# Head-attention stage: set-up of the three block-diagonal value buffers split between the Vector and GpSimd engines, with one pair of semaphores per buffer

A Trainium2 kernel in raw Bass, reviewed for correctness before it was run.

## The reference

~~~python
import numpy as np
import jax
import jax.numpy as jnp
def _softmax(x, axis=-1):
    return jax.nn.softmax(x, axis=axis)
def _gelu(x):
    return jax.nn.gelu(x, approximate=True)
def _silu(x):
    return jax.nn.silu(x)
def _sigmoid(x):
    return jax.nn.sigmoid(x)
def _layernorm(x, axis=-1, eps=1e-05):
    m = jnp.mean(x, axis=axis, keepdims=True)
    v = jnp.var(x, axis=axis, keepdims=True)
    return (x - m) / jnp.sqrt(v + eps)
def _scatter_add(tgt, idx, src, axis=0):
    return tgt.at[idx].add(src)
def _segment_sum(src, seg, n):
    return jax.ops.segment_sum(src, seg, n)
kernel_name = 'mk_adaln_d2_jaxref_r8_ddb0ee'
def setup_inputs(seed: int=0):
    np.random.seed(seed)
    _w = jnp.asarray
    def _L0_attn_setup():
        import jax, jax.numpy as jnp
        import numpy as np
        H, KV, HD, HID = (32, 8, 128, 512)
        THETA, FACTOR, HI_FF, LO_FF, ORIG_MAX = (500000.0, 8.0, 4.0, 1.0, 1024)
        def _llama3_inv_freq():
            inv = 1.0 / THETA ** (np.arange(0, HD, 2, dtype=np.float64) / HD)
            wavelen = 2.0 * np.pi / inv
            low_wl = ORIG_MAX / LO_FF
            high_wl = ORIG_MAX / HI_FF
            smooth = (ORIG_MAX / wavelen - LO_FF) / (HI_FF - LO_FF)
            scaled = np.where(wavelen > low_wl, inv / FACTOR, inv)
            mid = (wavelen <= low_wl) & (wavelen >= high_wl)
            scaled = np.where(mid, (1 - smooth) * inv / FACTOR + smooth * inv, scaled)
            return scaled.astype(np.float32)
        def _rope_cos_sin(T):
            inv = _llama3_inv_freq()
            pos = np.arange(T, dtype=np.float32)
            freqs = pos[:, None] * inv[None, :]
            emb = np.concatenate([freqs, freqs], axis=-1)
            return (jnp.asarray(np.cos(emb)), jnp.asarray(np.sin(emb)))
        def _rotate_half(x):
            x1, x2 = jnp.split(x, 2, axis=-1)
            return jnp.concatenate([-x2, x1], axis=-1)
        key = jax.random.key(seed)
        ks = jax.random.split(key, 5)
        s = 1.0 / np.sqrt(HID)
        return {'x': jax.random.normal(ks[0], (1, 256, HID), jnp.float32), 'wq': jax.random.normal(ks[1], (HID, H * HD), jnp.float32) * s, 'wk': jax.random.normal(ks[2], (HID, KV * HD), jnp.float32) * s, 'wv': jax.random.normal(ks[3], (HID, KV * HD), jnp.float32) * s, 'wo': jax.random.normal(ks[4], (H * HD, HID), jnp.float32) * s}
    _L0_attn_in = _L0_attn_setup()
    def _L0_ffn_setup():
        import jax, jax.numpy as jnp
        import numpy as np
        key = jax.random.key(seed)
        k1, k2 = jax.random.split(key)
        B, S, D_IN, D_OUT = (4, 256, 512, 512)
        input = jax.random.normal(k1, (B, S, D_IN), dtype=jnp.float32)
        bound = 1.0 / np.sqrt(D_IN)
        weight = jax.random.uniform(k2, (D_OUT, D_IN), dtype=jnp.float32, minval=-bound, maxval=bound)
        scale_param = jnp.ones((D_OUT,), dtype=jnp.float32)
        return {'input': input, 'weight': weight, 'scale_param': scale_param}
    _L0_ffn_in = _L0_ffn_setup()
    _L0_c = _w((lambda *s: np.random.randn(*s).astype(np.float32) * 0.05)(4, 512))
    _L0_wmod = _w((lambda *s: np.random.randn(*s).astype(np.float32) * 0.05)(512, 6 * 512) * 512 ** (-0.5))
    def _L1_attn_setup():
        import jax, jax.numpy as jnp
        import numpy as np
        HIDDEN = 512
        NUM_HEADS = 32
        HEAD_DIM = HIDDEN // NUM_HEADS
        THRESH = 0.001
        key = jax.random.key(seed)
        ks = jax.random.split(key, 9)
        w_std = 0.02
        x = jax.random.normal(ks[0], (4, 512, HIDDEN), dtype=jnp.float32)
        Wq = jax.random.normal(ks[1], (HIDDEN, HIDDEN), dtype=jnp.float32) * w_std
        bq = jax.random.normal(ks[2], (HIDDEN,), dtype=jnp.float32) * w_std
        Wk = jax.random.normal(ks[3], (HIDDEN, HIDDEN), dtype=jnp.float32) * w_std
        bk = jax.random.normal(ks[4], (HIDDEN,), dtype=jnp.float32) * w_std
        Wv = jax.random.normal(ks[5], (HIDDEN, HIDDEN), dtype=jnp.float32) * w_std
        bv = jax.random.normal(ks[6], (HIDDEN,), dtype=jnp.float32) * w_std
        Wo = jax.random.normal(ks[7], (HIDDEN, HIDDEN), dtype=jnp.float32) * w_std
        bo = jax.random.normal(ks[8], (HIDDEN,), dtype=jnp.float32) * w_std
        return {'x': x, 'Wq': Wq, 'bq': bq, 'Wk': Wk, 'bk': bk, 'Wv': Wv, 'bv': bv, 'Wo': Wo, 'bo': bo}
    _L1_attn_in = _L1_attn_setup()
    def _L1_ffn_setup():
        import jax, jax.numpy as jnp
        import numpy as np
        R = 16
        LORA_ALPHA = 16
        SCALING = LORA_ALPHA / R
        key = jax.random.key(seed)
        kx, kr, ka = jax.random.split(key, 3)
        B, S, D, DO, E = (4, 256, 512, 512, 8)
        x = jax.random.normal(kx, (B, S, D), dtype=jnp.float32)
        bound_r = 1.0 / np.sqrt(D)
        route_w = jax.random.uniform(kr, (E, D), jnp.float32, -bound_r, bound_r)
        bound_a = 1.0 / np.sqrt(D)
        A = jax.random.uniform(ka, (E, R, D), jnp.float32, -bound_a, bound_a)
        kb = jax.random.fold_in(key, 7)
        Bw = jax.random.normal(kb, (E, DO, R), dtype=jnp.float32) * 0.02
        return {'x': x, 'route_w': route_w, 'A': A, 'Bw': Bw}
    _L1_ffn_in = _L1_ffn_setup()
    _L1_c = _w((lambda *s: np.random.randn(*s).astype(np.float32) * 0.05)(4, 512))
    _L1_wmod = _w((lambda *s: np.random.randn(*s).astype(np.float32) * 0.05)(512, 6 * 512) * 512 ** (-0.5))
    _d = {'L0_attn_x': _L0_attn_in['x'], 'L0_attn_wq': _L0_attn_in['wq'], 'L0_attn_wk': _L0_attn_in['wk'], 'L0_attn_wv': _L0_attn_in['wv'], 'L0_attn_wo': _L0_attn_in['wo'], 'L0_ffn_weight': _L0_ffn_in['weight'], 'L0_ffn_scale_param': _L0_ffn_in['scale_param'], 'L0_c': _L0_c, 'L0_wmod': _L0_wmod, 'L1_attn_Wq': _L1_attn_in['Wq'], 'L1_attn_bq': _L1_attn_in['bq'], 'L1_attn_Wk': _L1_attn_in['Wk'], 'L1_attn_bk': _L1_attn_in['bk'], 'L1_attn_Wv': _L1_attn_in['Wv'], 'L1_attn_bv': _L1_attn_in['bv'], 'L1_attn_Wo': _L1_attn_in['Wo'], 'L1_attn_bo': _L1_attn_in['bo'], 'L1_ffn_route_w': _L1_ffn_in['route_w'], 'L1_ffn_A': _L1_ffn_in['A'], 'L1_ffn_Bw': _L1_ffn_in['Bw'], 'L1_c': _L1_c, 'L1_wmod': _L1_wmod}
    _x0 = _d['L0_attn_x']
    _d['L0_attn_x'] = jax.random.normal(jax.random.fold_in(jax.random.key(seed), 1), (4, 512, 512), dtype=_x0.dtype)
    del _x0
    return _d
def reference(L0_attn_x, L0_attn_wq, L0_attn_wk, L0_attn_wv, L0_attn_wo, L0_ffn_weight, L0_ffn_scale_param, L0_c, L0_wmod, L1_attn_Wq, L1_attn_bq, L1_attn_Wk, L1_attn_bk, L1_attn_Wv, L1_attn_bv, L1_attn_Wo, L1_attn_bo, L1_ffn_route_w, L1_ffn_A, L1_ffn_Bw, L1_c, L1_wmod):
    def _L0_attn_ref(x, wq, wk, wv, wo):
        import jax, jax.numpy as jnp
        import numpy as np
        H, KV, HD, HID = (32, 8, 128, 512)
        THETA, FACTOR, HI_FF, LO_FF, ORIG_MAX = (500000.0, 8.0, 4.0, 1.0, 1024)
        def _llama3_inv_freq():
            inv = 1.0 / THETA ** (np.arange(0, HD, 2, dtype=np.float64) / HD)
            wavelen = 2.0 * np.pi / inv
            low_wl = ORIG_MAX / LO_FF
            high_wl = ORIG_MAX / HI_FF
            smooth = (ORIG_MAX / wavelen - LO_FF) / (HI_FF - LO_FF)
            scaled = np.where(wavelen > low_wl, inv / FACTOR, inv)
            mid = (wavelen <= low_wl) & (wavelen >= high_wl)
            scaled = np.where(mid, (1 - smooth) * inv / FACTOR + smooth * inv, scaled)
            return scaled.astype(np.float32)
        def _rope_cos_sin(T):
            inv = _llama3_inv_freq()
            pos = np.arange(T, dtype=np.float32)
            freqs = pos[:, None] * inv[None, :]
            emb = np.concatenate([freqs, freqs], axis=-1)
            return (jnp.asarray(np.cos(emb)), jnp.asarray(np.sin(emb)))
        def _rotate_half(x):
            x1, x2 = jnp.split(x, 2, axis=-1)
            return jnp.concatenate([-x2, x1], axis=-1)
        B, T, _ = x.shape
        q = (x @ wq).reshape(B, T, H, HD).transpose(0, 2, 1, 3)
        k = (x @ wk).reshape(B, T, KV, HD).transpose(0, 2, 1, 3)
        v = (x @ wv).reshape(B, T, KV, HD).transpose(0, 2, 1, 3)
        cos, sin = _rope_cos_sin(T)
        q = q * cos + _rotate_half(q) * sin
        k = k * cos + _rotate_half(k) * sin
        rep = H // KV
        k = jnp.repeat(k, rep, axis=1)
        v = jnp.repeat(v, rep, axis=1)
        scores = jnp.einsum('bhtd,bhsd->bhts', q, k) * (1.0 / np.sqrt(HD))
        mask = jnp.tril(jnp.ones((T, T), dtype=bool))
        scores = jnp.where(mask, scores, -jnp.inf)
        att = jax.nn.softmax(scores, axis=-1)
        out = jnp.einsum('bhts,bhsd->bhtd', att, v)
        out = out.transpose(0, 2, 1, 3).reshape(B, T, H * HD)
        return out @ wo
    def _L0_ffn_ref(input, weight, scale_param):
        import jax, jax.numpy as jnp
        import numpy as np
        row_scale = jnp.clip(jnp.mean(jnp.abs(weight), axis=1), 1e-08, None)
        binary_weight = jnp.sign(weight / row_scale[:, None])
        out = jnp.einsum('bsi,oi->bso', input, binary_weight)
        out = out * row_scale[None, None, :] * scale_param[None, None, :]
        return jnp.nan_to_num(out, nan=0.0, posinf=1000000.0, neginf=-1000000.0)
    def _L1_attn_ref(x, Wq, bq, Wk, bk, Wv, bv, Wo, bo):
        import jax, jax.numpy as jnp
        import numpy as np
        HIDDEN = 512
        NUM_HEADS = 32
        HEAD_DIM = HIDDEN // NUM_HEADS
        THRESH = 0.001
        B, S, Hd = x.shape
        H, D = (NUM_HEADS, HEAD_DIM)
        q = (x @ Wq.T + bq).reshape(B, S, H, D)
        k = (x @ Wk.T + bk).reshape(B, S, H, D)
        v = (x @ Wv.T + bv).reshape(B, S, H, D)
        inv_sqrt_d = np.float32(1.0 / np.sqrt(D))
        scores = jnp.einsum('bshd,bsgd->bshg', q, k) * inv_sqrt_d
        scores = jnp.where(scores > THRESH, scores, -jnp.inf)
        attn = jax.nn.softmax(scores, axis=-1)
        out = jnp.einsum('bshg,bsgd->bshd', attn, v).reshape(B, S, Hd)
        return out @ Wo.T + bo
    def _L1_ffn_ref(x, route_w, A, Bw):
        import jax, jax.numpy as jnp
        import numpy as np
        R = 16
        LORA_ALPHA = 16
        SCALING = LORA_ALPHA / R
        logits = jnp.einsum('bsd,ed->bse', x, route_w)
        topk_v, topk_idx = jax.lax.top_k(logits, 1)
        E = logits.shape[-1]
        route_weight = jax.nn.one_hot(topk_idx[..., 0], E, dtype=logits.dtype) * topk_v
        h = jnp.einsum('bsd,erd->bser', x, A)
        wh = route_weight[..., None] * h
        out = jnp.einsum('bser,eor->bso', wh, Bw) * SCALING
        return out
    x = L0_attn_x
    mod = (_silu(L0_c) @ L0_wmod).reshape(L0_c.shape[0], 6, 1, -1)
    sa, ca, ga, sb, cb, gb = (mod[:, 0], mod[:, 1], mod[:, 2], mod[:, 3], mod[:, 4], mod[:, 5])
    ga = (2 * (ga >= 0) - 1) * jnp.maximum(jnp.abs(ga), 0.25)
    gb = (2 * (gb >= 0) - 1) * jnp.maximum(jnp.abs(gb), 0.25)
    h = _layernorm(x, axis=-1) * (1 + ca) + sa
    x = x + ga * _L0_attn_ref(h, L0_attn_wq, L0_attn_wk, L0_attn_wv, L0_attn_wo)
    h = _layernorm(x, axis=-1) * (1 + cb) + sb
    x = x + gb * _L0_ffn_ref(h, L0_ffn_weight, L0_ffn_scale_param)
    mod = (_silu(L1_c) @ L1_wmod).reshape(L1_c.shape[0], 6, 1, -1)
    sa, ca, ga, sb, cb, gb = (mod[:, 0], mod[:, 1], mod[:, 2], mod[:, 3], mod[:, 4], mod[:, 5])
    ga = (2 * (ga >= 0) - 1) * jnp.maximum(jnp.abs(ga), 0.25)
    gb = (2 * (gb >= 0) - 1) * jnp.maximum(jnp.abs(gb), 0.25)
    h = _layernorm(x, axis=-1) * (1 + ca) + sa
    x = x + ga * _L1_attn_ref(h, L1_attn_Wq, L1_attn_bq, L1_attn_Wk, L1_attn_bk, L1_attn_Wv, L1_attn_bv, L1_attn_Wo, L1_attn_bo)
    h = _layernorm(x, axis=-1) * (1 + cb) + sb
    x = x + gb * _L1_ffn_ref(h, L1_ffn_route_w, L1_ffn_A, L1_ffn_Bw)
    return x
_drawn_inputs = setup_inputs
def setup_inputs(seed=0):
    import zlib
    import numpy as np
    out = dict(_drawn_inputs(seed))
    spreads = {'L0_ffn_scale_param': (1.0, 0.552)}
    factors = {'L1_attn_Wq': 5.976,
     'L1_attn_bq': 8.0,
     'L1_attn_Wk': 5.961,
     'L1_attn_bk': 8.0,
     'L1_attn_Wv': 4.326,
     'L1_attn_bv': 8.0,
     'L1_attn_Wo': 4.302,
     'L1_attn_bo': 8.0,
     'L1_ffn_route_w': 5.101,
     'L1_ffn_A': 4.473,
     'L1_ffn_Bw': 4.341,
     'L1_c': 2.974,
     'L1_wmod': 2.99}
    for name, (base, spread) in spreads.items():
        noise = np.random.default_rng([zlib.crc32(name.encode()), seed]).standard_normal(out[name].shape)
        drawn = base * np.exp(spread * noise) if base else spread * noise
        out[name] = jnp.asarray(drawn.astype(out[name].dtype))
    for name, factor in factors.items():
        out[name] = (out[name] * factor).astype(out[name].dtype)
    return out
~~~

## The kernel before

This version passed the check below.

Parts that the change does not touch are left out, as marked.

~~~python
from contextlib import ExitStack
import numpy as np
import concourse.bass as bass
from concourse import mybir
F32 = mybir.dt.float32
F32R = mybir.dt.float32r
BF16 = mybir.dt.bfloat16
I32 = mybir.dt.int32
ALU = mybir.AluOpType
ACT = mybir.ActivationFunctionType
AX = mybir.AxisListType
P = 128
B, T, D = 4, 512, 512
KT = D // P
HB = 2
NT = HB * T // P
TT = T // P
G, R0, HD = 8, 4, 128
H1, D1 = 32, 16
THRESH = 0.001
NE, R1 = 8, 16
EPS = 1e-5
MASKED = -1e30
MAGIC = 0x5F3759DF
LIMIT = 1000000.0
FIRST_SEM = 160
# ... lines 27 to 42 left out
class Stage:
# ... lines 44 to 47 left out
    def sb(self, name, shape, dt=F32):
        return self.ctx.enter_context(self.nc.sbuf_tensor(f"{self.name}_{name}", shape, dt))
    def ps(self, name, shape):
        return self.ctx.enter_context(self.nc.psum_tensor(f"{self.name}_{name}", shape, F32))
    def sem(self, name):
        s = self.ctx.enter_context(self.nc.semaphore(f"{self.name}_{name}", num=FIRST_SEM + len(self.sems)))
# ... lines 54 to 61 left out
def stage_modulation(nc, held, a):
    with Stage(nc, "mod") as st:
        consts = held.consts
        NCH = 6
# ... lines 66 to 88 left out
        COLS = [0, 1, 3, 4]
# ... lines 90 to 163 left out
class SignWeights:
    def __init__(self, ctx, nc, a):
        sb = lambda n, s, dt=F32: ctx.enter_context(nc.sbuf_tensor(n, s, dt))
# ... lines 167 to 173 left out
    def his(self, act):
        act.wait_ge(self.came, 32)
        for k in range(KT):
            self.nc.scalar.activation(self.sgn[:, k], self.wT[:, k], ACT.Sign).then_inc(self.signed, 1)
    def los(self, pool):
        pass
QKV_ORDER = (1, 0, 2)
class QkvWeights:
    def __init__(self, ctx, nc, a):
        sb = lambda n, s, dt=F32: ctx.enter_context(nc.sbuf_tensor(n, s, dt))
# ... lines 184 to 201 left out
    def lo_part(self, i, k):
        return self.nc.gpsimd.tensor_tensor(self.wl[:, i, k], self.raw[:, i, k], self.wh[:, i, k].bitcast(F32), ALU.subtract)
    def los(self, pool):
        for k in range(KT):
            pool.wait_ge(self.hi, k + 1)
            self.lo_part(QKV_ORDER[0], k).then_inc(self.lo, 1)
class LoraWeights:
    def __init__(self, ctx, nc, a):
        sb = lambda n, s, dt=F32: ctx.enter_context(nc.sbuf_tensor(n, s, dt))
# ... lines 211 to 225 left out
    def los(self, pool):
        NA = self.NA
        self.nc.gpsimd.memset(self.ah[:, :, NA:].bitcast(F32), 0.0).then_inc(self.padded, 1)
        self.nc.gpsimd.memset(self.al[:, :, NA:].bitcast(F32), 0.0).then_inc(self.padded, 1)
        pool.wait_ge(self.hi, 2)
        self.nc.gpsimd.tensor_tensor(self.al[:, :, 0:NA], self.rawA[:], self.ah[:, :, 0:NA].bitcast(F32), ALU.subtract).then_inc(self.lo, 1)
        self.nc.gpsimd.tensor_tensor(self.bl[:], self.rawB[:], self.bh[:].bitcast(F32), ALU.subtract).then_inc(self.lo, 1)
def load_gates(eng, held, a, which, half, sem):
    for b in range(HB):
        eng.dma_start(held.gate[:, b, :], a["gates"][which, bass.ds(half * HB + b, 1), :].to_broadcast([P, D])).then_inc(sem, 16)
    eng.wait_ge(sem, 16 * HB)
def stage_norm(nc, held, a, layer, which, half, residual=None, weights=None, ahead=None):
    with Stage(nc, f"ln{layer}{which}") as st:
# ... lines 239 to 259 left out
        NEWTON = 3
        with nc.Block() as block:
            @block.sync
            def _(sp):
# ... lines 264 to 268 left out
                if residual is None:
                    load_gates(sp, held, a, 0, half, gate_in)
            @block.gpsimd
            def _(pool):
                if residual is not None:
                    for j in range(NT):
                        if j % TT:
                            nc.gpsimd.tensor_tensor(y[:, j, :], y[:, j, :], gate[:, j // TT, :], ALU.mult).then_inc(gated, 1)
                if weights:
                    for n, (what, i) in enumerate(FIRST_PARTS):
                        pool.wait_ge(split_hi, n + 1)
                        weights.split_lo(what, i).then_inc(split_lo, 1)
                if ahead:
                    ahead.los(pool)
                for k in range(KT):
                    pool.wait_ge(act_hi, k + 1)
                    nc.gpsimd.tensor_tensor(hl[:, k, 0:T], hf[:, k, :], hh[:, k, 0:T].bitcast(F32), ALU.subtract).then_inc(pool_lo, 1)
                for k in range(2):
                    pool.wait_ge(dve_hi, k + 1)
                    nc.gpsimd.tensor_tensor(hl[:, k, T:2 * T], hf[:, KT + k, :], hh[:, k, T:2 * T].bitcast(F32),
                                            ALU.subtract).then_inc(pool_lo, 1)
            @block.vector
# ... lines 291 to 379 left out
class GroupWeights:
    def __init__(self, ctx, nc, a):
        sb = lambda n, s, dt=F32: ctx.enter_context(nc.sbuf_tensor(n, s, dt))
        QW = R0 * HD
# ... lines 384 to 388 left out
    def load_qkv(self, eng, sem, g):
        QW = R0 * HD
        eng.dma_start(self.raw_q[:], self.a["wq"][:, bass.ds(g * QW, QW)].rearrange("(k p) n -> p k n", p=P)).then_inc(sem, 16)
        eng.dma_start(self.raw_kv[:], self.a["wkv"][:, :, bass.ds(g * HD, HD)].rearrange("w (k p) n -> p w k n", p=P)).then_inc(sem, 16)
    def load_o(self, eng, sem, g):
        QW = R0 * HD
        eng.dma_start(self.raw_o[:], self.a["wo"][bass.ds(g * QW, QW), :].rearrange("(h p) n -> p h n", p=P)).then_inc(sem, 16)
    def parts(self, what, i):
        if what == "q":
# ... lines 398 to 405 left out
    def split_lo(self, what, i):
        raw, hi, lo = self.parts(what, i)
        return self.nc.gpsimd.tensor_tensor(lo, raw, hi.bitcast(F32), ALU.subtract)
FIRST_PARTS = [("kv", 0), ("q", 0), ("kv", 1), ("q", 1), ("q", 2), ("q", 3)]
GB = 8
UNITS = GB * HB
NH = UNITS * R0
KEYS_AT = [None] + [R0 * (u - 1) + (u > 1) for u in range(1, UNITS)]
VALUES_AT = [None] + [R0 * (u - 1) + 2 for u in range(1, UNITS)]
STEP_KINDS = [[(kind, at.index(n)) for kind, at in (("K", KEYS_AT), ("V", VALUES_AT)) if n in at]
              + [("Q", n + 2)] * (n + 2 < NH) for n in range(NH)]
STEP_KINDS[0].reverse()
PROJ = [("K", 0), ("Q", 0), ("V", 0), ("Q", 1)] + [p for step in STEP_KINDS for p in step]
STEP_PROJ = [[PROJ.index(p) for p in step] for step in STEP_KINDS]
ROPE = [e for e, (kind, _) in enumerate(PROJ) if kind != "V"]
S_AT = [(0, 0), (1, 0), (0, P), (2, 0)]
S_OF = [[0, 2], [1], [3]]
P_OFF = [P * i * (i + 1) // 2 for i in range(TT)]
NARROW = 192
PAD = NARROW - P
PT_OFF = [0, 4 * P, 8 * P + PAD, 7 * P + PAD]
PT_CHUNK = ((0, 4 * P), (4 * P, 3 * P), (7 * P + PAD, 3 * P))
PT_OF = (0, 1, 2, 2)
LARGEST = 3e38
# ... lines 430 to 444 left out
SPLITS = weight_splits()
SPLIT_LIST = [s for step in SPLITS for s in step]
def stage_groups(nc, held, a, wts, g):
    QS = HD ** -0.5
    with Stage(nc, "gqa") as st:
# ... lines 450 to 484 left out
        NTILES = NH // 2 * TT
# ... lines 486 to 493 left out
        with nc.Block() as block:
# ... lines 495 to 704 left out
            def _(dve):
# ... lines 706 to 800 left out
                for d in range(NTILES - TT, NTILES):
                    add(d)
            @block.gpsimd
            def _(pool):
                def rope(e):
                    kind, i = PROJ[e]
                    if kind == "V":
                        return
                    r = ROPE.index(e)
                    pool.wait_ge(rotated, 2 * r + 2)
                    nc.gpsimd.tensor_tensor(rot[r % 2][:], rot[r % 2][:], held.sinT, ALU.mult).then_inc(sined, 1)
                    pool.wait_ge(sined, r + 1)
                    pool.wait_ge(cosed, r + 1)
                    nc.gpsimd.tensor_tensor(full[r % 2][:], full[r % 2][:], rot[r % 2][:], ALU.add).then_inc(roped, 1)
                def rope_lo_part(e):
                    kind, i = PROJ[e]
                    if kind == "V":
                        return
                    r = ROPE.index(e)
                    pool.wait_ge(rope_hi, r + 1)
                    hi, lo = (kh[i % 2], kl[i % 2]) if kind == "K" else (qh[i % 2], ql[i % 2])
                    nc.gpsimd.tensor_tensor(lo[:], full[r % 2][:], hi[:].bitcast(F32), ALU.subtract).then_inc(rope_lo, 1)
                rope(0)
                rope(1)
# ... lines 825 to 829 left out
                for n in range(NH):
# ... lines 831 to 833 left out
                    for what, i, group, user in SPLITS[n]:
                        done += 1
                        pool.wait_ge(w_hi, done)
                        wts.split_lo(what, i).then_inc(w_lo, 1)
def stage_sign_ffn(nc, held, a, signs, half):
    with Stage(nc, "ffn0") as st:
# ... lines 840 to 848 left out
        with nc.Block() as block:
# ... lines 850 to 859 left out
                    mm.then_inc(full, 1)
            @block.vector
            def _(dve):
                def replace(j):
                    dve.wait_ge(marked, j + 1)
                    dve.wait_ge(zeroed, j + 1)
                    nc.vector.copy_predicated(z[:, j], wild[:, j], clip[:, j]).then_inc(put, 1)
                for j in range(NT):
                    dve.wait_ge(full, j + 1)
                    nc.vector.tensor_tensor(z[:, j], ps[j][:], rs[:], ALU.mult).then_inc(scaled, 1)
                    dve.wait_ge(scaled, j + 1)
                    nc.vector.tensor_tensor(same[:, j], z[:, j], z[:, j], ALU.is_equal).then_inc(equal, 1)
                    nc.vector.tensor_scalar(clip[:, j], z[:, j], LIMIT, -LIMIT, ALU.min, ALU.max).then_inc(clipped, 1)
                    nc.vector.tensor_scalar(wild[:, j], z[:, j], 0.0, 0.0, ALU.mult, ALU.not_equal).then_inc(marked, 1)
                    if j >= 2:
                        replace(j - 2)
                replace(NT - 2)
                replace(NT - 1)
            @block.gpsimd
            def _(pool):
                for j in range(NT):
                    pool.wait_ge(clipped, j + 1)
                    pool.wait_ge(equal, j + 1)
                    nc.gpsimd.tensor_tensor(clip[:, j], clip[:, j], same[:, j], ALU.mult).then_inc(zeroed, 1)
LO = 32
def stage_qkv(nc, held, a, ws):
    with Stage(nc, "qkv") as st:
        hh, hl = held.hh, held.hl
        wh, wl, bias, vbias = ws.wh, ws.wl, ws.bias, ws.vbias
        NB = 4
        flat = [st.sb(f"flat{i}", [P, T]) for i in range(NB)]
        rest = [st.sb(f"rest{i}", [P, T]) for i in range(NB)]
        ps = [st.ps(f"ps{i}", [P, T]) for i in range(8)]
        w_lo, b_scaled, full, left, turned = (st.sem(n) for n in ("w_lo", "b_scaled", "full", "left", "turned"))
        stored = [st.sem(f"stored{i}") for i in range(NB)]
        items = [(w, b, m) for w in QKV_ORDER for b in range(HB) for m in range(KT)]
        N = len(items)
        FIRST_V = 2 * HB * KT
        with nc.Block() as block:
            @block.sync
            def _(sp):
                for n, (w, b, m) in enumerate(items):
                    sp.wait_ge(turned, n + 1)
                    src = rest[n % NB]
                    if w == 2:
                        dst = a["vp"][b].rearrange("(t r) x -> r t x", r=KT)[m]
                        sp.dma_start(dst, src[:]).then_inc(stored[n % NB], 16)
                    else:
                        dst = a["kp" if w == 1 else "qp"][b, :, 4 * m:4 * m + 4].rearrange("j d l x -> (d l) j x")
                        sp.dma_start(dst, src[:].rearrange("p (j x) -> p j x", j=4)).then_inc(stored[n % NB], 16)
                for i in range(NB):
                    sp.wait_ge(stored[i], 16 * (N // NB))
            @block.tensor
            def _(pe):
                for n, (w, b, m) in enumerate(items):
                    if n >= 8:
                        if n - 8 < FIRST_V:
                            pe.wait_ge(left, n - 7)
                        else:
                            pe.wait_ge(turned, n - 7)
                    for k in range(KT):
                        if b == 0 and m == 0 and n:
                            pe.wait_ge(w_lo, (QKV_ORDER.index(w) - 1) * KT + k + 1)
                        if w == 2:
                            t = slice(b * T + m * P, b * T + (m + 1) * P)
                            for i, (hp, wp) in enumerate(((hh, wh), (hl, wh), (hh, wl))):
                                mm = pe.matmul(ps[n % 8][:], hp[:, k, t], wp[:, w, k, :],
                                               start=(k == 0 and i == 0), stop=(k == KT - 1 and i == 2))
                        else:
                            c = slice(m * P, (m + 1) * P)
                            for i, (wp, hp) in enumerate(((wh, hh), (wh, hl), (wl, hh))):
                                mm = pe.matmul(ps[n % 8][:], wp[:, w, k, c], hp[:, k, b * T:(b + 1) * T],
                                               start=(k == 0 and i == 0), stop=(k == KT - 1 and i == 2))
                    mm.then_inc(full, 1)
            @block.scalar
            def _(act):
                act.wait_ge(b_scaled, 1)
                for n, (w, b, m) in enumerate(items[:FIRST_V]):
                    act.wait_ge(full, n + 1)
                    if n >= NB:
                        act.wait_ge(turned, n - NB + 1)
                    nc.scalar.activation(flat[n % NB][:], ps[n % 8][:], ACT.Identity, bias=bias[:, w, m:m + 1],
                                         scale=D1 ** -0.5 if w == 0 else 1.0).then_inc(left, 1)
            @block.vector
            def _(dve):
                nc.vector.tensor_scalar(bias[:, 0], bias[:, 0], D1 ** -0.5, None, ALU.mult).then_inc(b_scaled, 1)
                for n in range(N):
                    if n >= NB:
                        dve.wait_ge(stored[n % NB], 16 * (n // NB))
                    if n < FIRST_V:
                        dve.wait_ge(left, n + 1)
                        nc.vector.transpose(rest[n % NB][:], flat[n % NB][:]).then_inc(turned, 1)
                    else:
                        dve.wait_ge(full, n + 1)
                        nc.vector.tensor_tensor(rest[n % NB][:], ps[n % 8][:], vbias[:], ALU.add).then_inc(turned, 1)
            @block.gpsimd
            def _(pool):
                for w in QKV_ORDER[1:]:
                    for k in range(KT):
                        ws.lo_part(w, k).then_inc(w_lo, 1)
UB = 4
LU = LO // UB
LC = 4
TC = 4 * LC
CU = LU // LC
UNITS1 = UB * HB
ROWS = 4 * D1
CHUNKS = UNITS1 * CU
VW = D1 + 1
def stage_head_attention(nc, held, a):
    with Stage(nc, "heads") as st:
        NR, NS, NO, NU = 5, 4, 4, 3
        qq = [st.sb(f"qq{i}", [P, LU, P]) for i in range(NU)]
        kd = [st.sb(f"kd{i}", [P, 4 * LU, 4, H1]) for i in range(NU)]
        bd = [st.sb(f"bd{i}", [P, 4 * LU, 4, VW]) for i in range(NU)]
        sc = [st.sb(f"sc{i}", [P, TC, H1]) for i in range(NR)]
        prob = [st.sb(f"prob{i}", [P, TC, H1]) for i in range(NR)]
        pt = [st.sb(f"pt{i}", [P, TC, H1]) for i in range(NR)]
        top = [st.sb(f"top{i}", [P, TC, 1]) for i in range(NR)]
        rden = [st.sb(f"rden{i}", [P, LC, 4, 1]) for i in range(2)]
        o = st.sb("o", [P, D1, 4, LO])
        pS = [st.ps(f"pS{i}", [P, TC, H1]) for i in range(NS)]
        pO = [st.ps(f"pO{i}", [P, LC, 4, VW]) for i in range(NO)]
        qk_in = [st.sem(f"qk_in{u}") for u in range(UNITS1)]
        v_in = [st.sem(f"v_in{u}") for u in range(UNITS1)]
        k_zeroed, v_zeroed, ones = [st.sem(f"k_zeroed{i}") for i in range(NU)], st.sem("v_zeroed"), st.sem("ones")
        s_full, copied, top_done, shifted, exp_done, masked, turned = (st.sem(n) for n in (
            "s_full", "copied", "top_done", "shifted", "exp_done", "masked", "turned"))
        o_full, recip, o_left, o_out = st.sem("o_full"), st.sem("recip"), st.sem("o_left"), st.sem("o_out")
        def load_scores(eng, u):
            b, ls = u // UB, slice(u % UB * LU, u % UB * LU + LU)
            eng.dma_start(qq[u % NU][0:ROWS], a["qp"][b, :, :, ls, :].rearrange("j d l x -> (j d) l x")).then_inc(qk_in[u], 16)
            if u < NU:
                eng.wait_ge(k_zeroed[u], 1)
            for j in range(4):
                eng.dma_start(kd[u % NU][D1 * j:D1 * j + D1, :, j], a["kp"][b, j, :, ls, :].rearrange("d l (r h) -> d (l r) h", h=H1)
                              ).then_inc(qk_in[u], 16)
        def load_values(eng, u):
            b, l0 = u // UB, u % UB * LU
            if u < NU:
                eng.wait_ge(ones, 4 * (u + 1))
            for r in range(4):
                t0 = (LO * r + l0) * KT
                src = a["vp"][b, t0:t0 + KT * LU, :].rearrange("t (g x) -> g t x", g=H1)
                eng.dma_start(bd[u % NU][32 * r:32 * r + 32, :, r, 0:D1], src).then_inc(v_in[u], 16)
        with nc.Block() as block:
            @block.sync
            def _(sp):
                def store(b):
                    sp.wait_ge(o_left, CHUNKS // HB * (b + 1))
                    for j in range(4):
                        sp.dma_start(a["attn"][b].rearrange("(d h) t -> h d t", h=H1)[:, :, j * P:(j + 1) * P],
                                     o[32 * j:32 * j + 32].rearrange("p x r l -> p x (r l)")).then_inc(o_out, 16)
                for u in range(UNITS1 + 1):
                    if u < UNITS1:
                        if u >= NU:
                            sp.wait_ge(s_full, CU * (u - NU + 1))
                        load_scores(sp, u)
                    if u:
                        if u > NU:
                            sp.wait_ge(o_full, CU * (u - NU))
                        load_values(sp, u - 1)
                for b in range(HB):
                    store(b)
                sp.wait_ge(o_out, 64 * HB)
            @block.tensor
            def _(pe):
                def scores(c):
                    u, l0 = c // CU, c % CU * LC
                    if c % CU == 0:
                        pe.wait_ge(qk_in[u], 80)
                    if c >= NS:
                        pe.wait_ge(copied, c - NS + 1)
                    for l in range(LC):
                        for r in range(4):
                            mm = pe.matmul(pS[c % NS][32 * r:32 * r + 32, 4 * l:4 * l + 4, :].rearrange("p j g -> p (j g)"),
                                           qq[u % NU][0:ROWS, l0 + l, r * H1:(r + 1) * H1],
                                           kd[u % NU][0:ROWS, 4 * (l0 + l) + r].rearrange("p j g -> p (j g)"), start=True, stop=True)
                    mm.then_inc(s_full, 1)
                def weigh(c):
                    u, s0 = c // CU, c % CU * TC
                    if c % CU == 0:
                        pe.wait_ge(v_in[u], 64)
                    pe.wait_ge(turned, c + 1)
                    if c >= NO:
                        pe.wait_ge(o_left, c - NO + 1)
                    for l in range(LC):
                        for j in range(4):
                            mm = pe.matmul(pO[c % NO][32 * j:32 * j + 32, l].rearrange("p r x -> p (r x)"), pt[c % NR][:, 4 * l + j, :],
                                           bd[u % NU][:, s0 + 4 * l + j].rearrange("p r x -> p (r x)"), start=True, stop=True)
                    mm.then_inc(o_full, 1)
                LAG = 4
                for c in range(CHUNKS + LAG):
                    if c < CHUNKS:
                        scores(c)
                    if c >= LAG:
                        weigh(c - LAG)
            @block.scalar
            def _(act):
                def exps(c):
                    act.wait_ge(shifted, c + 1)
                    nc.scalar.activation(prob[c % NR][:], prob[c % NR][:], ACT.Exp).then_inc(exp_done, 1)
                zeros = held.mask[:, 0:P].rearrange("p (o x) -> p o x", o=1).to_broadcast([P, 4 * LU, P])
                nc.scalar.copy(kd[2][:].rearrange("p s j g -> p s (j g)"), zeros).then_inc(k_zeroed[2], 1)
                for c in range(CHUNKS + 1):
                    if c < CHUNKS:
                        act.wait_ge(s_full, c + 1)
                        if c >= NR:
                            act.wait_ge(masked, c - NR + 1)
                        nc.scalar.copy(sc[c % NR][:], pS[c % NS][:]).then_inc(copied, 1)
                    if c:
                        exps(c - 1)
            @block.vector
            def _(dve):
                def tops(c):
                    dve.wait_ge(copied, c + 1)
                    if c >= NR:
                        dve.wait_ge(shifted, c - NR + 1)
                    nc.vector.tensor_reduce(top[c % NR][:], sc[c % NR][:], AX.X, ALU.max).then_inc(top_done, 1)
                def threshold(c):
                    dve.wait_ge(exp_done, c + 1)
                    nc.vector.scalar_tensor_tensor(prob[c % NR][:], sc[c % NR][:], THRESH, prob[c % NR][:],
                                                   ALU.is_gt, ALU.mult).then_inc(masked, 1)
                def turn(c):
                    dve.wait_ge(masked, c + 1)
                    if c >= NR:
                        dve.wait_ge(o_full, c - NR + 1)
                    nc.vector.transpose(pt[c % NR][:].rearrange("p t h -> p (t h)"),
                                        prob[c % NR][:].rearrange("p t h -> p (t h)")).then_inc(turned, 1)
                def output(c):
                    b, l0 = c // (UB * CU), c % (UB * CU) * LC
                    dve.wait_ge(o_full, c + 1)
                    nc.vector.reciprocal(rden[c % 2][:], pO[c % NO][:, :, :, D1:]).then_inc(recip, 1)
                    dve.wait_ge(recip, c + 1)
                    if b and l0 == 0:
                        dve.wait_ge(o_out, 64 * b)
                    nc.vector.tensor_tensor(o[:, :, :, l0:l0 + LC].rearrange("p x j l -> p l j x"), pO[c % NO][:, :, :, 0:D1],
                                            rden[c % 2][:].to_broadcast([P, LC, 4, D1]), ALU.mult).then_inc(o_left, 1)
                nc.vector.memset(kd[0][:], 0.0).then_inc(k_zeroed[0], 1)
                for i in range(NU):
                    nc.vector.memset(bd[i][:], 0.0).then_inc(v_zeroed, 1)
                    dve.wait_ge(v_zeroed, i + 1)
                    for r in range(4):
                        nc.vector.memset(bd[i][32 * r:32 * r + 32, :, r, D1:], 1.0).then_inc(ones, 1)
                for c in range(CHUNKS + 6):
                    if c < CHUNKS:
                        tops(c)
                    if 2 <= c < CHUNKS + 2:
                        threshold(c - 2)
                        turn(c - 2)
                    if c >= 6:
                        output(c - 6)
            @block.gpsimd
            def _(pool):
                nc.gpsimd.memset(kd[1][:], 0.0).then_inc(k_zeroed[1], 1)
                for c in range(CHUNKS):
                    pool.wait_ge(top_done, c + 1)
                    if c >= NR:
                        pool.wait_ge(turned, c - NR + 1)
                    nc.gpsimd.tensor_tensor(prob[c % NR][:], sc[c % NR][:], top[c % NR][:].to_broadcast([P, TC, H1]),
                                            ALU.subtract).then_inc(shifted, 1)
def stage_attention_out(nc, held, a, half):
    with Stage(nc, "wo1") as st:
        y, hh, hl = held.y, held.hh, held.hl
        raw = st.sb("raw", [P, KT, D])
        at = st.sb("at", [P, KT, HB * T])
        wh, wl = st.sb("wh", [P, KT, D], F32R), st.sb("wl", [P, KT, D], F32R)
        bo = st.sb("bo", [P, D])
        ps = [st.ps(f"ps{i}", [P, D]) for i in range(8)]
        w_in, b_in, w_hi, w_lo, hi, lo, full, biased = (st.sem(n) for n in (
            "w_in", "b_in", "w_hi", "w_lo", "hi", "lo", "full", "biased"))
        gate_in = st.sem("gate_in")
        a_in = [[st.sem(f"a_in{b}{k}") for k in range(KT)] for b in range(HB)]
        with nc.Block() as block:
            @block.sync
            def _(sp):
                for b in range(HB):
                    for k in range(KT):
                        sp.dma_start(at[:, k, b * T:(b + 1) * T], a["attn"][b, k * P:(k + 1) * P, :]).then_inc(a_in[b][k], 16)
                sp.dma_start(bo[:], a["b1o"].rearrange("(o d) -> o d", o=1).to_broadcast([P, D])).then_inc(b_in, 16)
                load_gates(sp, held, a, 2, half, gate_in)
            @block.gpsimd
            def _(pool):
                for k in range(KT):
                    pool.wait_ge(w_hi, k + 1)
                    nc.gpsimd.tensor_tensor(wl[:, k], raw[:, k], wh[:, k].bitcast(F32), ALU.subtract).then_inc(w_lo, 1)
            @block.tensor
            def _(pe):
                pe.wait_ge(w_lo, KT)
                for j in range(NT):
                    pe.wait_ge(lo, (j // TT + 1) * KT)
                    for k in range(KT):
                        for i, (hp, wp) in enumerate(((hh, wh), (hh, wl), (hl, wh))):
                            mm = pe.matmul(ps[j][:], hp[:, k, j * P:(j + 1) * P], wp[:, k, :],
                                           start=(k == 0 and i == 0), stop=(k == KT - 1 and i == 2))
                    mm.then_inc(full, 1)
            @block.scalar
            def _(act):
                act.dma_start(raw[:], a["w1o"].rearrange("(k p) n -> p k n", p=P)).then_inc(w_in, 16)
                act.wait_ge(w_in, 16)
                for k in range(KT):
                    nc.scalar.copy(wh[:, k], raw[:, k]).then_inc(w_hi, 1)
                for i in range(HB * KT):
                    b, k = i // KT, i % KT
                    act.wait_ge(a_in[b][k], 16)
                    nc.scalar.copy(hh[:, k, b * T:(b + 1) * T], at[:, k, b * T:(b + 1) * T]).then_inc(hi, 1)
            @block.vector
            def _(dve):
                for i in range(HB * KT):
                    b, k = i // KT, i % KT
                    dve.wait_ge(hi, i + 1)
                    nc.vector.tensor_tensor(hl[:, k, b * T:(b + 1) * T], at[:, k, b * T:(b + 1) * T],
                                            hh[:, k, b * T:(b + 1) * T].bitcast(F32), ALU.subtract).then_inc(lo, 1)
                dve.wait_ge(b_in, 16)
                for j in range(NT):
                    dve.wait_ge(full, j + 1)
                    nc.vector.tensor_tensor(y[:, j, :], ps[j][:], bo[:], ALU.add).then_inc(biased, 1)
def stage_lora(nc, held, a, ws, half):
    with Stage(nc, "ffn1") as st:
        x, hh, hl = held.x, held.hh, held.hl
        NA, ah, al, bh, bl = ws.NA, ws.ah, ws.al, ws.bh, ws.bl
        gate = st.sb("gate", [P, HB, D])
        hs = st.sb("hs", [P, NT, NA])
        top = st.sb("top", [P, NT, 1])
        rank = st.sb("rank", [P, NT, NE])
        best = st.sb("best", [P, NT, 1])
        route = st.sb("route", [P, NT, NE])
        wt = st.sb("wt", [P, NT, NE * R1])
        wth, wtl = st.sb("wth", [P, NT * P], F32R), st.sb("wtl", [P, NT * P], F32R)
        yg = [st.sb(f"yg{i}", [P, D]) for i in range(2)]
        ps = [st.ps(f"ps{i}", [P, D]) for i in range(4)]
        pT = [st.ps(f"pT{i}", [P, T]) for i in range(2)]
        gate_in = st.sem("gate_in")
        h_full, h_left, pick, routed = (st.sem(n) for n in ("h_full", "h_left", "pick", "routed"))
        turned, hi, lo, full, gated, added, stored = (st.sem(n) for n in ("turned", "hi", "lo", "full", "gated", "added", "stored"))
        with nc.Block() as block:
            @block.sync
            def _(sp):
                for b in range(HB):
                    sp.dma_start(gate[:, b, :], a["gates"][3, bass.ds(half * HB + b, 1), :].to_broadcast([P, D])).then_inc(gate_in, 16)
                for j in range(NT):
                    sp.wait_ge(added, j + 1)
                    sp.dma_start(a["out"][bass.ds(half * HB * T + j * P, P), :], x[:, j, :]).then_inc(stored, 16)
                sp.wait_ge(stored, 16 * NT)
            @block.gpsimd
            def _(pool):
                for j in range(NT):
                    pool.wait_ge(gated, j + 1)
                    nc.gpsimd.tensor_tensor(x[:, j, :], x[:, j, :], yg[j % 2][:], ALU.add).then_inc(added, 1)
            @block.tensor
            def _(pe):
                for j in range(NT):
                    if j >= 4:
                        pe.wait_ge(h_left, j - 3)
                    for k in range(KT):
                        for i, (hp, wp) in enumerate(((hh, ah), (hh, al), (hl, ah))):
                            mm = pe.matmul(ps[j % 4][:, 0:NARROW], hp[:, k, j * P:(j + 1) * P], wp[:, k, :],
                                           start=(k == 0 and i == 0), stop=(k == KT - 1 and i == 2))
                    mm.then_inc(h_full, 1)
                pe.wait_ge(routed, 1)
                for b in range(HB):
                    for j in range(TT):
                        mm = pe.transpose(pT[b][:, j * P:(j + 1) * P], wt[:, b * TT + j, :], held.ident)
                    mm.then_inc(turned, 1)
                for j in range(NT):
                    pe.wait_ge(lo, j // TT + 1)
                    if j < 4:
                        pe.wait_ge(h_left, NT)
                    else:
                        pe.wait_ge(gated, j - 3)
                    for i, (wp, bp) in enumerate(((wth, bh), (wth, bl), (wtl, bh))):
                        mm = pe.matmul(ps[j % 4][:], wp[:, j * P:(j + 1) * P], bp[:], start=(i == 0), stop=(i == 2))
                    mm.then_inc(full, 1)
            @block.scalar
            def _(act):
                for j in range(NT):
                    act.wait_ge(h_full, j + 1)
                    nc.scalar.copy(hs[:, j, :], ps[j % 4][:, 0:NA]).then_inc(h_left, 1)
                for b in range(HB):
                    act.wait_ge(turned, b + 1)
                    nc.scalar.copy(wth[:, b * T:(b + 1) * T], pT[b][:]).then_inc(hi, 1)
# ... lines 1241 to 1273 left out
def build(nc, a):
    with ExitStack() as ctx:
        sb = lambda n, s, dt=F32: ctx.enter_context(nc.sbuf_tensor(n, s, dt))
        held = Held()
        W = 3 * T + P + NE
# ... lines 1279 to 1287 left out
        def working(wctx, name):
            wsb = lambda n, s, dt=F32: wctx.enter_context(nc.sbuf_tensor(f"{name}_{n}", s, dt))
# ... lines 1290 to 1316 left out
def kernel(**inputs):
# ... lines 1318 to 1322 left out
    wq = i["L0_attn_wq"]
    dim_head = _np.arange(D).reshape(H1, D1).T.reshape(-1)
    arrays = {
        "x": i["L0_attn_x"].reshape(B * T, D), "wq": wq, "wkv": _np.stack([i["L0_attn_wk"], i["L0_attn_wv"]]),
# ... lines 1327 to 1338 left out
    a = {k[3:]: nc.dram_tensor(k, v.shape, _mybir.dt.from_np(v.dtype), kind="ExternalInput").ap() for k, v in arrays.items()}
    a["out"] = nc.dram_tensor("out", (B * T, D), F32, kind="ExternalOutput").ap()
    a["gates"] = nc.dram_tensor("gates", (4, B, D), F32).ap()
    a["row_scale"] = nc.dram_tensor("row_scale", (D,), F32).ap()
    for n, shape in (("qp", (HB, 4, D1, LO, P)), ("kp", (HB, 4, D1, LO, P)), ("vp", (HB, T, D))):
        a[n] = nc.dram_tensor(n, shape, F32).ap()
    a["attn"] = nc.dram_tensor("attn", (HB, D, T), F32).ap()
# ... lines 1346 to 1349 left out
~~~

## The change

The value buffers `bd[0..2]` must be zeroed and given a column of ones in each diagonal block before the value loads fill in the rest. The Vector engine used to prepare all three at the head of the stage, which delayed its first `tops`. The change leaves only `bd[0]` on the Vector engine and moves `bd[1]` and `bd[2]` to GpSimd, which apart from its `kd[1]` memset is otherwise idle until the first `top_done`. `v_zeroed` and `ones` become one semaphore per buffer, so each counter has a single incrementing engine and `load_values` waits only for its own buffer.

~~~diff
--- before.py
+++ after.py
@@ -981,9 +981,10 @@
         pS = [st.ps(f"pS{i}", [P, TC, H1]) for i in range(NS)]
         pO = [st.ps(f"pO{i}", [P, LC, 4, VW]) for i in range(NO)]
         qk_in = [st.sem(f"qk_in{u}") for u in range(UNITS1)]
         v_in = [st.sem(f"v_in{u}") for u in range(UNITS1)]
-        k_zeroed, v_zeroed, ones = [st.sem(f"k_zeroed{i}") for i in range(NU)], st.sem("v_zeroed"), st.sem("ones")
+        k_zeroed, v_zeroed = [st.sem(f"k_zeroed{i}") for i in range(NU)], [st.sem(f"v_zeroed{i}") for i in range(NU)]
+        ones = [st.sem(f"ones{i}") for i in range(NU)]
         s_full, copied, top_done, shifted, exp_done, masked, turned = (st.sem(n) for n in (
             "s_full", "copied", "top_done", "shifted", "exp_done", "masked", "turned"))
         o_full, recip, o_left, o_out = st.sem("o_full"), st.sem("recip"), st.sem("o_left"), st.sem("o_out")
         def load_scores(eng, u):
@@ -996,9 +997,9 @@
                               ).then_inc(qk_in[u], 16)
         def load_values(eng, u):
             b, l0 = u // UB, u % UB * LU
             if u < NU:
-                eng.wait_ge(ones, 4 * (u + 1))
+                eng.wait_ge(ones[u], 4)
             for r in range(4):
                 t0 = (LO * r + l0) * KT
                 src = a["vp"][b, t0:t0 + KT * LU, :].rearrange("t (g x) -> g t x", g=H1)
                 eng.dma_start(bd[u % NU][32 * r:32 * r + 32, :, r, 0:D1], src).then_inc(v_in[u], 16)
@@ -1095,13 +1096,12 @@
                         dve.wait_ge(o_out, 64 * b)
                     nc.vector.tensor_tensor(o[:, :, :, l0:l0 + LC].rearrange("p x j l -> p l j x"), pO[c % NO][:, :, :, 0:D1],
                                             rden[c % 2][:].to_broadcast([P, LC, 4, D1]), ALU.mult).then_inc(o_left, 1)
                 nc.vector.memset(kd[0][:], 0.0).then_inc(k_zeroed[0], 1)
-                for i in range(NU):
-                    nc.vector.memset(bd[i][:], 0.0).then_inc(v_zeroed, 1)
-                    dve.wait_ge(v_zeroed, i + 1)
-                    for r in range(4):
-                        nc.vector.memset(bd[i][32 * r:32 * r + 32, :, r, D1:], 1.0).then_inc(ones, 1)
+                nc.vector.memset(bd[0][:], 0.0).then_inc(v_zeroed[0], 1)
+                dve.wait_ge(v_zeroed[0], 1)
+                for r in range(4):
+                    nc.vector.memset(bd[0][32 * r:32 * r + 32, :, r, D1:], 1.0).then_inc(ones[0], 1)
                 for c in range(CHUNKS + 6):
                     if c < CHUNKS:
                         tops(c)
                     if 2 <= c < CHUNKS + 2:
@@ -1111,8 +1111,14 @@
                         output(c - 6)
             @block.gpsimd
             def _(pool):
                 nc.gpsimd.memset(kd[1][:], 0.0).then_inc(k_zeroed[1], 1)
+                for i in range(1, NU):
+                    nc.gpsimd.memset(bd[i][:], 0.0).then_inc(v_zeroed[i], 1)
+                    pool.wait_ge(v_zeroed[i], 1)
+                    for r in range(4):
+                        nc.gpsimd.memset(bd[i][32 * r:32 * r + 32, :, r, D1:], 1.0).then_inc(ones[i], 1)
+                        pool.wait_ge(ones[i], r + 1)
                 for c in range(CHUNKS):
                     pool.wait_ge(top_done, c + 1)
                     if c >= NR:
                         pool.wait_ge(turned, c - NR + 1)
~~~

## The check

The check is the build for the chip, then a run in the instruction-level simulator with its race detector on. The run must end, and the outputs must be finite and agree with the reference within bounds. The ways it can end:

A. it passes
B. a data race: two accesses to the same memory (SBUF, PSUM or DRAM) that nothing orders, a PSUM bank conflict among them
C. a semaphore race: a wait that different increments can meet, or an increment or clear that is not ordered with a wait and can change what the wait sees
D. deadlock or hang: instructions wait on each other for ever, whether the build finds the cycle, the simulator stops, or the run times out
E. NaN or inf turns up in an output or on the way
F. wrong values: finite, but they differ from the reference by more than the check allows
G. a read of memory that was never written or still holds another tile's data, or an access out of bounds
H. the build refuses the kernel: no space, an operand or instruction that the hardware rules do not allow, or a check of the builder such as low-precision accumulation
I. the chip stops the program with an error

## The review, before the run

**Ordering of the `bd` writes.** Each buffer gets three kinds of write: the zero memset, four ones memsets, and the value DMAs.
- For `bd[0]`, DVE issues the zero memset, then `dve.wait_ge(v_zeroed[0], 1)`, then the ones memsets.
- For `bd[1]` and `bd[2]`, Pool does the same with `pool.wait_ge(v_zeroed[i], 1)`.
- The overlap of zeros and ones is therefore ordered by a completed semaphore on both engines. The Trainium skill's GPSIMD Engine Reference says consecutive Pool instructions are no barrier between its cores, so this wait matters, and it is present.
- The four ones memsets of a buffer touch partitions `32 * r:32 * r + 32`, which are disjoint. Pool also waits `ones[i]` at `r + 1` after each.
- The value DMAs write `0:D1` after `eng.wait_ge(ones[u], 4)`. The ones were issued after the zero wait, so this also orders the DMA after the zero memset.

**Readers of `bd`.** Only `weigh` reads it, after `pe.wait_ge(v_in[u], 64)`, which is four DMAs of 16. The chain memset, `ones`, SP, DMA, `v_in`, PE covers the zeros and ones that the DMAs do not overwrite. Reuse for `u >= 3` still goes through `sp.wait_ge(o_full, CU * (u - NU))`. At `load_values(3)` the loop has `u = 4`, so the wait is `o_full >= 2`, and both chunks of unit 0 have been read.

**Counts.** `ones[i]` receives exactly 4 increments and is awaited at 4 by SP. Pool's own waits are 1 to 4. `v_zeroed[i]` receives 1 and is awaited at 1. No other use of the old scalar names remains in the stage: `load_values`, the DVE set-up and the Pool set-up are the only three places.

**Semaphore races.** A shared `ones` counter incremented by two engines would have let Pool's increments satisfy a wait meant for `bd[0]`. The lists prevent that: DVE alone increments index 0, and Pool alone increments indices 1 and 2.

**Deadlock.** Pool's new prologue waits only on its own increments, so it always reaches the `top_done` loop. SP runs scores 0, scores 1, values 0, scores 2, values 1, then scores 3 behind `s_full >= 2`. `k_zeroed[1]` is still Pool's first instruction. PE needs units 0 to 2 of scores before `weigh(0)`, and none of those loads depends on a `weigh`. DVE's `tops(0)` needs only `copied`, so Pool's later start on `shifted` is a delay and not a cycle.

**Stage entry and memory reuse.** Pool already wrote `kd[1]`, ACT `kd[2]` and SP `qq` at stage entry with no stage-local wait against the earlier stage. Pool writing `bd[1]` and `bd[2]` there relies on the same boundary. Nothing on DVE touches those two buffers afterwards.

**Build limits.** Semaphores in the stage go from 32 to 36: 8 + 8 + 3 + 3 + 3 + 7 + 4. From `FIRST_SEM = 160` the last number is 195, against 256 per core. All are created through `st.sem`, so they join the same bookkeeping as the others, and their names are distinct. SBUF and PSUM allocations are unchanged.

**Operand rules.** Pool's memset of a full fp32 4-D buffer already exists for `kd[1]`. The ones memset starts at partition 0, 32, 64 or 96 and spans 32 partitions, with 32 elements at a step of 4 × 17 = 68. DVE accepted the same pattern. The operand is in SBUF, so GpSimd's lack of PSUM access is not involved.

**Numerics and initialisation.** The constants and regions are identical to before. Every partition and column of all three buffers is zeroed, and column `D1` of block `r` is set to 1 in its 32 partitions. The softmax denominator is unchanged.

**Least trusted place.** The four extra semaphore numbers, 192 to 195, because the numbering of the weight classes' semaphores and the stage's clearing code are not shown. Next comes the partial-partition strided memset on GpSimd, which has no precedent in the visible code. Neither has a concrete failure behind it.

Chances: A 94%, B 1.5%, C 1.5%, D 0.5%, E 0.3%, F 0.5%, G 0.2%, H 1.3%, I 0.2%.

Forecast: A

## The result

The version passed the check. It also gave the right result on a Trainium2 chip.

## An earlier try

An earlier version of this change failed with a data race:

~~~text
RaceCondition: Serialization hazard (Pool instruction with Q7 core 0 writing SBUF partitions 32-47 then Pool instruction with Q7 core 2 writing SBUF partitions 32-47): the earlier instruction is Pool instruction #385 and engine Pool is only synchronized with Pool instructions through #383 when the current instruction issues; two Q7 cores both reading, or both writing, the same 16 SBUF partitions at the same time can corrupt data and hang the Pool engine (seen on trn2 hardware). Make the Pool engine wait for the earlier instruction's completion before it issues the current one.
Earlier instruction:
I-13417 :  PL Memset out=[dt.float32@heads_bd1_set+69665:[[2176, 32], [68, 32]]] mode=Const constant=1065353216  update:S[heads_ones1]++1
Current instruction:
I-13420 :  PL Memset out=[dt.float32@heads_bd2_set:[[2176, 128], [1, 2176]]] mode=Const constant=0  update:S[heads_v_zeroed2]++1
~~~

From that version to this one:

~~~diff
--- before.py
+++ after.py
@@ -1111,18 +1111,19 @@
                         output(c - 6)
             @block.gpsimd
             def _(pool):
                 nc.gpsimd.memset(kd[1][:], 0.0).then_inc(k_zeroed[1], 1)
                 for i in range(1, NU):
                     nc.gpsimd.memset(bd[i][:], 0.0).then_inc(v_zeroed[i], 1)
                     pool.wait_ge(v_zeroed[i], 1)
                     for r in range(4):
                         nc.gpsimd.memset(bd[i][32 * r:32 * r + 32, :, r, D1:], 1.0).then_inc(ones[i], 1)
+                        pool.wait_ge(ones[i], r + 1)
                 for c in range(CHUNKS):
                     pool.wait_ge(top_done, c + 1)
                     if c >= NR:
                         pool.wait_ge(turned, c - NR + 1)
                     nc.gpsimd.tensor_tensor(prob[c % NR][:], sc[c % NR][:], top[c % NR][:].to_broadcast([P, TC, H1]),
                                             ALU.subtract).then_inc(shifted, 1)
 def stage_attention_out(nc, held, a, half):
     with Stage(nc, "wo1") as st:
         y, hh, hl = held.y, held.hh, held.hl
~~~

## Which parts matter

Each of these was run through the same check:

- the change without its part at lines 1115 to 1115 (from `for c in range(CHUNKS):`) of the kernel before: deadlocked ("DeadlockException: Deadlock detected! / simulate(): machine quiescent with 5 timeline(s) still parked — deadlock: /   core 0 I-12496: parked on SemWait { wait: SyncWait { sync_type: semaphore, id: 183, ant_name: Some("heads_ones1"), wait_mode: sem_ge_imm, wait_value: Some(4), wait_reg: None }, receive_overhead_ns: 0 }")

## Why

**The Pool-to-Pool boundary between buffers decides this case.** The earlier try lacked `pool.wait_ge(ones[i], r + 1)` and failed. The diff between the two versions is that one line, so the wait cures that race.

The two instructions in the error write different tensors. The earlier one is at `heads_bd1_set+69665`. With a row of 2176 elements, 69665 = 32 × 2176 + 33, and 33 = 1 × 17 + 16. That is partition 32, block 1, column `D1`: the ones memset of `i = 1, r = 1`. The later one is the zero memset of all 128 partitions of `bd[2]`. No byte is shared.

The rule concerns cores and partitions. The message says core 0 wrote partitions 32-47 in the 32-partition memset, and core 2 was to write them in the full one. Pool was synchronized only through #383. Counting back from `r = 1` at #385, `r = 0` is #384 and the zero memset of `bd[1]` is #383. So `pool.wait_ge(v_zeroed[1], 1)` had covered the zeros, and nothing covered the ones.

In the version that passed, Pool sees `ones[1]` reach 4 before it issues the `bd[2]` memset. All four ones memsets are then complete.

**The same wait closes the end of the prologue.** After `bd[2]`, Pool's next engine instruction is the 128-partition `tensor_tensor` into `prob[0]`. Its `top_done` wait follows from scores, `copied` and `tops`, none of which depends on the ones of `bd[2]`. By the same rule the wait on `ones[2]` at 4 is needed there. Dropping it only there was not run.

**Zeros before ones.** `pool.wait_ge(v_zeroed[i], 1)` orders the full memset before the partial ones, which overwrite part of it and whose partitions may fall to other cores. Without it a late zero could erase a one in the denominator column. This was not run.

**Two full memsets in a row passed without a wait.** The memsets of `kd[1]` and `bd[1]` stand next to each other with no wait, and the check passed. Both span 128 partitions, so each core serves the same partitions in both; this reading fits the message's rule.

**The value loads.** SP waits with `eng.wait_ge(ones[u], 4)`. The run without the Pool part shows that Pool is the only source for index 1. In SP's code, `load_values(sp, 1)` follows the unit-2 score loads at `u = 2`. The waiter parked on `heads_ones1` for 4, while the DVE set-up increments only `ones[0]`, so no holder exists. That run says nothing about whether Pool's own waits are needed.

**One semaphore per buffer.** DVE increments `ones[0]` and Pool `ones[1]` and `ones[2]`. A single `ones` counter would let four Pool increments meet the wait for `bd[0]` while DVE was still writing. This was not run.

**Not settled.** The four ones memsets of one buffer cover disjoint partitions, so a single wait at 4 after the inner loop may be enough; not run. The code of `Stage` that clears or bounds the semaphores is left out above; the pass shows only that it copes with four more.

## On a chip

This version also gave the right result on a Trainium2 chip, so the ordinary question is answered. The tool message says overlapping Q7 cores can corrupt data and hang the Pool engine on trn2 hardware, and one right run cannot show that every timing is safe; for that the argument rests on the completion waits in the code.

## The review in hindsight

The forecast was right, and the step that decided it was noting that both the zero memset and the ones memsets on Pool are followed by completed-semaphore waits.

There is one real flaw. "Pool also waits `ones[i]` at `r + 1` after each" is reported as an extra beside the disjoint partitions, not as the line on which the pass depends. For Pool's new memsets, the review checked Pool-to-Pool order within one `bd` buffer, by overlapping bytes. It never put the ones of `bd[1]` next to the zeros of `bd[2]`, or the ones of `bd[2]` next to the first `tensor_tensor`. Those pairs share partitions in different tensors, and the first is where the earlier try failed.

It did name the "partial-partition strided memset on GpSimd" among the least trusted places, then said "Neither has a concrete failure behind it". The partition spans, 32 against 128, were readable in the code. However, the skill's fixed mapping of cores to partitions would not by itself reveal that core 0 serves partitions 32-47 in such a memset; the tool message does.

## What to carry to other kernels

When work moves from the Vector engine to GpSimd, check each pair of Pool instructions whose partition ranges start or end differently, even if they write different tensors. The Trainium skill's GPSIMD Engine Reference says consecutive Pool instructions are no barrier between cores, and the failed try shows that two cores both writing the same 16 partitions is a reported race without a shared byte. Where the two can put different cores on the same partitions, both reading or both writing, wait for the earlier instruction's completion before issuing the later one, whichever of them is the partial-range one. When one counter's increments are split over two engines and a wait for part of them could be met by either engine's, give each buffer its own semaphore and confirm that every wait still has a producer.
